# A change to a kernel

A Trainium2 kernel in raw Bass. Each change is traced through the code before it is run; then its result is given, and at the end why.

## The inputs

From the reference program:

~~~python
kernel_name = 'mk_xattn_ffn_d4_seqx_r4_0c9775'
~~~

The reference program's inputs, by name, type and shape:

~~~text
x: float32 [8, 256, 256]
ctx_1024: float32 [8, 256, 256]
L0_xattn_w_q: float32 [256, 256]
L0_xattn_w_kv: float32 [256, 32]
L0_xattn_w_concat: float32 [256, 256]
L0_ffn_gate_w: float32 [16, 256]
L0_ffn_gate_b: float32 [16]
L0_ffn_We1: float32 [16, 256, 128]
L0_ffn_be1: float32 [16, 128]
L0_ffn_We2: float32 [16, 128, 256]
L0_ffn_be2: float32 [16, 256]
L0_ffn_We3: float32 [16, 256, 128]
L0_ffn_be3: float32 [16, 128]
L0_ffn_ws1: float32 [256, 256]
L0_ffn_bs1: float32 [256]
L0_ffn_ws2: float32 [256, 256]
L0_ffn_bs2: float32 [256]
L0_ffn_ws3: float32 [256, 256]
L0_ffn_bs3: float32 [256]
L1_xattn_W_Q: float32 [16, 256, 16]
L1_xattn_W_K: float32 [16, 256, 16]
L1_xattn_W_V: float32 [16, 256, 16]
L1_xattn_g_w: float32 [256, 256]
L1_xattn_g_b: float32 [256]
L1_xattn_out_w: float32 [256, 256]
L1_xattn_out_b: float32 [256]
L1_ffn_gate_w: float32 [256, 8]
L1_ffn_gate_b: float32 [8]
L1_ffn_w1: float32 [8, 256, 1024]
L1_ffn_b1: float32 [8, 1024]
L1_ffn_w2: float32 [8, 1024, 256]
L1_ffn_b2: float32 [8, 256]
L2_xattn_wq: float32 [256, 256]
L2_xattn_bq: float32 [256]
L2_xattn_wk: float32 [256, 256]
L2_xattn_bk: float32 [256]
L2_xattn_wv: float32 [256, 256]
L2_xattn_bv: float32 [256]
L2_xattn_wo: float32 [256, 256]
L2_xattn_bo: float32 [256]
L2_ffn_Wq: float32 [256, 256]
L2_ffn_bq: float32 [256]
L2_ffn_Wk: float32 [256, 256]
L2_ffn_bk: float32 [256]
L2_ffn_Wv: float32 [256, 256]
L2_ffn_bv: float32 [256]
L2_ffn_Wp: float32 [256, 256]
L2_ffn_bp: float32 [256]
L2_ffn_Wr: float32 [15, 256]
L2_ffn_br: float32 [15]
L2_ffn_Ws: float32 [2, 256]
L2_ffn_bs: float32 [2]
L2_ffn_temperature: float32 [16, 1, 1]
L2_ffn_query_embedding: float32 [16, 1, 16]
L3_xattn_Wq: float32 [16, 256, 64]
L3_xattn_Wk: float32 [16, 256, 64]
L3_xattn_Wv: float32 [16, 256, 64]
L3_xattn_Wo: float32 [1024, 256]
L3_ffn_Ws1: float32 [256, 128]
L3_ffn_Ws2: float32 [128, 256]
L3_ffn_W1: float32 [8, 256, 128]
L3_ffn_W2: float32 [8, 128, 256]
L3_ffn_Wr: float32 [256, 8]
~~~

## The kernel

This version passes the check below. Parts that the changes do not touch are left out, as marked.

~~~python
from contextlib import ExitStack
import numpy as np
import concourse.bass as bass
from concourse import mybir
F32 = mybir.dt.float32
BF16 = mybir.dt.bfloat16
F32R = mybir.dt.float32r
I32 = mybir.dt.int32
ALU = mybir.AluOpType
ACT = mybir.ActivationFunctionType
AX = mybir.AxisListType
P = 128
B, S, D = 8, 256, 256
# ... lines 14 to 16 left out
H = 16
# ... lines 18 to 20 left out
        self.bank = {u: i % n for i, u in enumerate(uses)}
# ... lines 22 to 48 left out
        self.bank = {u: i % n for i, (u, _) in enumerate(uses)}
# ... lines 50 to 67 left out
        return self.before(st, next(v for v, _ in self.uses if self.bank[v] == self.bank[u]))
    def per(self, u):
        return self.in_step(Step(DEPTH), self.bank[u])
class Common:
    def __init__(self, nc, ctx, io):
# ... lines 73 to 83 left out
        self.landed = [[ctx.enter_context(nc.semaphore(f"g_landed{layer}_{i}")) for i in range(B)] for layer in range(2)]
        self.moved = [ctx.enter_context(nc.semaphore(f"g_scattered{layer}")) for layer in range(2)]
# ... lines 86 to 97 left out
def load_x(nc, g):
    with ExitStack() as ctx:
        loaded = ctx.enter_context(nc.semaphore("x_loaded"))
        block = ctx.enter_context(nc.Block())
# ... lines 102 to 204 left out
ADDS = {-1: [0, 1], 0: [2, 3], 1: [4, 5], 2: [6, 7]}
NORMS = [[0, 1], [2, 3], [4, 5, 6, 7]]
def with_arrivals(s, step):
    adds = [("arrive", b) for b in ADDS.get(s, [])] + [("factors", b) for b in ADDS.get(s, []) if b in (n[-1] for n in NORMS)]
    gathers = [("gather", b) for b in GATHERS.get(s, [])]
    return gathers + adds + step if s < 0 else gathers + step + adds
def context_first(steps):
    early = [("k", 0), ("v", 0)]
    return [steps[0] + early] + [[u for u in step if u not in early] for step in steps[1:]]
def first_of(b):
    return next(together[0] for together in NORMS if b in together)
def add_to_x(dve, g, b, y):
    xb = g.x[:, bass.ds(b * TT, TT), :]
    op = dve.tensor_tensor(xb, xb, y, ALU.add)
    return op
def next_stats(dve, g, b):
    for t in range(TT):
        i = b * TT + t
# ... lines 223 to 231 left out
class Ring:
    def __init__(self, uses, n):
        self.place = {u: i for i, u in enumerate(uses)}
        self.n = n
    def slot(self, u):
        return self.place[u] % self.n
    def earlier(self, u):
        return self.place[u] // self.n
    def done(self, u):
        return self.place[u] // self.n + 1
def at_least(eng, sem, count):
    if count > 0:
        eng.wait_ge(sem, count)
HEAD_EXTRAS = {0: [("neg1", 3), ("xT", 0), ("weigh3", 4)], 1: [("q", 0), ("out1", 4)],
               2: [("weigh0", 3), ("T0", 4), ("T1", 4)], 3: [("k", 0)], 4: [("neg0", 2), ("weigh1", 3), ("aT", 4)],
               5: [("v", 0), ("out0", 3), ("norm", -1)], 6: [("weigh2", 3)], 7: [("y", 4)]}
ROUTED_EXTRAS = {0: [("neg1", 3), ("xT", 0), ("weigh3", 4), ("y", 5)], 1: [("q", 0), ("out1", 4), ("norm", -1)],
                 2: [("square", 0), ("weigh0", 3), ("T0", 4), ("T1", 4)], 3: [("k", 0), ("sums", 0)],
                 4: [("neg0", 2), ("weigh1", 3), ("aT", 4), ("roots", 0)], 5: [("gate", 4), ("out0", 3)],
                 6: [("weigh2", 3), ("gexp", 4), ("v", 0), ("scale", 0)], 7: [("qT", 0), ("factor", 4)]}
MOVES = [("ctx", -1, (False,)), ("neg1_out", 3, (False, True)), ("q_in", 1, (False,)), ("neg1_in", 3, (False, True)),
         ("k_in", 1, (False, True)), ("q_out", 1, (True,)), ("q_in", 1, (True,)), ("q_out", 0, (False,)),
         ("neg0_out", 2, (False, True)), ("k_out", 0, (False, True)), ("neg0_in", 2, (False, True))]
def head_steps(routed):
    n_b = B * len(routed)
    of_layer = lambda b, which: 0 <= b < n_b and routed[b // B] == which
    steps, moves = [], []
    for s in range(-1, n_b + LOOKAHEAD):
        step = []
        for n in range(H // 2):
            step += [(f"score{n}", s - 3), (f"max{n}", s - 2)]
            for which, extras in ((True, ROUTED_EXTRAS), (False, HEAD_EXTRAS)):
                step += [(what, s - part) for what, part in extras.get(n, []) if of_layer(s - part, which)]
        steps.append([(what, b) for what, b in step if 0 <= b < n_b])
        moves += [(what, s - part) for what, part, kinds in MOVES
                  if 0 <= s - part < n_b and routed[(s - part) // B] in kinds]
    return steps, moves
# ... lines 269 to 273 left out
def attention16(nc, g, name, layers, shared_kv=False, arriving=False):
# ... lines 275 to 279 left out
    scale = 0.25
    bias = not shared_kv
    L = [Layer(i, w, router) for i, (w, router) in enumerate(layers)]
# ... lines 283 to 285 left out
    steps, moves = head_steps([l.router for l in L])
    if arriving:
        steps = context_first([with_arrivals(i - 1, step) for i, step in enumerate(steps)])
    moves = [(what, b) for what, b in moves if not (shared_kv and what in ("k_out", "k_in"))]
    flat = [u for step in steps for u in step]
    small = ("xT", "q", "k", "v", "qT", "neg0", "neg1", "T0", "T1", "aT", "gate", "y")
    gp = Ring([u for u in flat if u[0] in small], 2)
    with ExitStack() as ctx:
        sb = lambda n, s, t=F32: ctx.enter_context(nc.sbuf_tensor(f"{name}_sb_{n}", s, t))
        sems = []
        def sem(n):
            sems.append(ctx.enter_context(nc.semaphore(f"{name}_{n}")))
            return sems[-1]
# ... lines 299 to 319 left out
        oraw = sb("oraw", [P, 4, S])
# ... lines 321 to 327 left out
        if L[-1].router:
# ... lines 329 to 337 left out
            factor = sb("factor", [P, TT])
        ps = lambda n, k: [ctx.enter_context(nc.psum_tensor(f"{name}_{n}{i}", [P, TT, S], F32)) for i in range(k)]
        GP, EX, OT = ps("gp", 2), ps("ex", 2), ps("ot", 2)
        MX = ctx.enter_context(nc.psum_tensor(f"{name}_mx", [P, 2, TT, S], F32))
# ... lines 342 to 350 left out
        k_hi = sem("k_hi")
# ... lines 352 to 357 left out
        gp_full, gp_read = [sem(f"gp_full{i}") for i in range(2)], [sem(f"gp_read{i}") for i in range(2)]
# ... lines 359 to 361 left out
        ot_read = [sem(f"ot_read{i}") for i in range(2)]
        gp_of = lambda what, b: GP[gp.slot((what, b))]
        def free(eng, what, b):
            at_least(eng, gp_read[gp.slot((what, b))], gp.earlier((what, b)))
        def full(eng, what, b):
            eng.wait_ge(gp_full[gp.slot((what, b))], gp.done((what, b)))
        def read(eng, what, b):
            eng.wait_ge(gp_read[gp.slot((what, b))], gp.done((what, b)))
# ... lines 370 to 374 left out
        for i, l in enumerate(L):
# ... lines 376 to 379 left out
            early, late = (first_loads, loads) if i == 0 else (later_loads, later_loads)
# ... lines 381 to 515 left out
        def _(act):
# ... lines 517 to 519 left out
            if L[-1].router:
                act.activation(sp_t[:, 1, :], sp_t[:, 0, :], ACT.Abs).then_inc(act_step, 1)
                act.wait_ge(act_step, 1)
                act.activation(sp_t[:, 1, :], sp_t[:, 1, :], ACT.Exp, scale=-1.0).then_inc(act_step, 1)
                act.wait_ge(act_step, 2)
                act.activation(sp_t[:, 2, :], sp_t[:, 1, :], ACT.Ln, bias=1.0).then_inc(softplus, 1)
            def split_rows(what, b, whole, hi, split, out, biases):
# ... lines 527 to 536 left out
                op.then_inc(gp_read[gp.slot((what, b))], 1)
            for step in steps:
                for what, b in step:
                    bank = gp.slot((what, b)) if (what, b) in gp.place else None
                    if what == "xT":
# ... lines 542 to 544 left out
                        act.activation(xnT[:], GP[bank][:], ACT.Copy).then_inc(gp_read[bank], 1)
# ... lines 546 to 554 left out
                    elif what.startswith("neg") and routed(b):
# ... lines 556 to 559 left out
                        act.activation(negT[:, half_, :], GP[bank][0:8, 0, :], ACT.Copy).then_inc(gp_read[bank], 1)
# ... lines 561 to 563 left out
                    elif what == "k":
# ... lines 565 to 567 left out
                        act.activation(KP[:, b % KB, 0, :], GP[bank][:, 0, :], ACT.Identity, bias=of(b).bk[:, 0:1])\
                           .then_inc(k_hi, 1)
                    elif what.startswith("score"):
                        u = number(what)
                        group = 4 * b + u // 2
# ... lines 573 to 578 left out
                    elif what.startswith("out"):
# ... lines 580 to 583 left out
                        act.activation(oraw[:, 2 * i:2 * i + 2, :], OT[i][:], ACT.Copy).then_inc(ot_read[i], 1)
                    elif what == "aT":
# ... lines 586 to 588 left out
                        act.activation(oT[:], GP[bank][:], ACT.Copy).then_inc(gp_read[bank], 1)
# ... lines 590 to 600 left out
        def _(pe):
# ... lines 602 to 613 left out
            for step in steps:
                for what, b in step:
# ... lines 616 to 618 left out
                    if what == "xT":
                        pe.wait_ge(xn_ready, b + 1)
                        transpose_xn(pe, g, xn, GP[bank]).then_inc(gp_full[bank], 1)
                    elif what == "q":
# ... lines 623 to 625 left out
                        op.then_inc(gp_full[bank], 1)
                    elif what == "qT":
                        pe.wait_ge(q_scaled, b - of(b).first + 1)
                        transpose_xn(pe, g, qtm, GP[bank]).then_inc(gp_full[bank], 1)
                    elif what == "k":
# ... lines 631 to 635 left out
                        features("k", b, of(b).wk, 1 if shared_kv else KD, xnT if routed(b) else kvT2[:, b % 2])\
                            .then_inc(gp_full[bank], 1)
                    elif what == "v":
                        has_weights(pe, b)
                        tokens("v", b, xnT if routed(b) else kvT2[:, b % 2], of(b).wv, VH * 16).then_inc(gp_full[bank], 1)
# ... lines 641 to 657 left out
                    elif what.startswith("neg"):
# ... lines 659 to 663 left out
                        op.then_inc(gp_full[bank], 1)
# ... lines 665 to 690 left out
                    elif what in ("T0", "T1"):
                        t = number(what)
                        for i in range(2):
                            pe.wait_ge(ot_read[i], b + 1)
# ... lines 695 to 697 left out
                        op.then_inc(gp_full[bank], 1)
                    elif what == "aT":
                        for t in range(TT):
                            read(pe, f"T{t}", b)
                        transpose_xn(pe, g, otm, GP[bank]).then_inc(gp_full[bank], 1)
                    elif what == "gate":
                        read(pe, "aT", b)
                        tokens("gate", b, oT, wr, H + 1).then_inc(gp_full[bank], 1)
                    elif what == "y":
                        read(pe, "aT", b)
                        tokens("y", b, oT, of(b).wo, D).then_inc(gp_full[bank], 1)
        @block.vector
        def _(dve):
# ... lines 711 to 725 left out
            def bias_q(b):
# ... lines 727 to 730 left out
                dve.tensor_tensor(qtm[:], GP[bank][:], over_tokens(bqt), ALU.add).then_inc(gp_read[bank], 1)
# ... lines 732 to 744 left out
            def gate_logits(b):
# ... lines 746 to 748 left out
                dve.tensor_tensor(lg[:, :, 0:H + 1], GP[bank][:, :, 0:H + 1],
                                  br[:].rearrange("p (a n) -> p a n", a=1).broadcast_to([P, TT, H + 1]), ALU.add)\
                   .then_inc(gp_read[bank], 1)
# ... lines 752 to 759 left out
            def gate_factor(b):
# ... lines 761 to 773 left out
                dve.tensor_tensor(factor[:], sm[:, :, 5], sm[:, :, 6], ALU.add)
# ... lines 775 to 777 left out
            for step in steps:
                for what, b in step:
# ... lines 780 to 784 left out
                    elif what == "norm" and arriving and b < B:
                        if b >= 1:
                            full(dve, "xT", b - 1)
# ... lines 788 to 794 left out
                    elif what == "scale":
                        scale_q(b)
                    elif what == "k" and shared_kv:
                        dve.wait_ge(k_hi, b + 1)
# ... lines 799 to 801 left out
                        op.then_inc(gp_read[bank], 1)
                    elif what == "v":
# ... lines 804 to 816 left out
                        op.then_inc(gp_read[bank], 1)
# ... lines 818 to 822 left out
                    elif what.startswith("neg") and not routed(b):
# ... lines 824 to 827 left out
                        dve.tensor_copy(negT[:, half_, :], GP[bank][0:8, 0, :]).then_inc(gp_read[bank], 1)
                    elif what in ("T0", "T1"):
# ... lines 830 to 836 left out
                        dve.tensor_tensor(otm[:, t, :].rearrange("p (h d) -> p h d", d=16), heads[:, :, 0:16],
                                          rden[:, t, :].rearrange("p (h a) -> p h a", a=1).broadcast_to([P, H, 16]),
                                          ALU.mult).then_inc(gp_read[bank], 1)
                    elif what == "gate":
                        gate_logits(b)
                    elif what == "factor":
                        gate_factor(b)
                    elif what == "y":
# ... lines 845 to 847 left out
                        if routed(b):
                            for t in range(TT):
                                xt = g.x[:, b % B * TT + t, :]
                                op = dve.scalar_tensor_tensor(out=xt, in0=GP[bank][:, t, :], scalar=factor[:, t:t + 1], in1=xt,
                                                              op0=ALU.mult, op1=ALU.add)
                        else:
                            op = add_to_x(dve, g, b % B, GP[bank][:])
                        op.then_inc(gp_read[bank], 1)
                        dve.drain()
                        next_stats(dve, g, b % B).then_inc(stats_ready, 1)
            dve.drain()
WIDE_ORDER = [("max0", 1), ("max1", 1), ("weigh6", 2), ("weigh7", 2), ("xT", 0),
              ("max2", 1), ("max3", 1), ("q0", 0), ("q1", 0),
              ("max4", 1), ("max5", 1), ("neg0", 1), ("y", 2),
              ("max6", 1), ("max7", 1), ("kv", 0), ("q2", 0), ("q3", 0), ("k0", 0), ("neg1", 1),
              ("score0", 1), ("score1", 1), ("k1", 0), ("k2", 0),
              ("score2", 1), ("score3", 1), ("weigh0", 1), ("k3", 0), ("weigh1", 1),
              ("score4", 1), ("score5", 1), ("weigh2", 1), ("v0", 0), ("weigh3", 1), ("v1", 0),
              ("score6", 1), ("score7", 1), ("weigh4", 1), ("v2", 0), ("norm", -1), ("weigh5", 1), ("v3", 0)]
def attention64(nc, g, name, w):
    io = g.io
    hd, C = 64, 8
    scale = 0.125
    steps = [[(what, s - part) for what, part in WIDE_ORDER if 0 <= s - part < B] for s in range(-1, B + 2)]
    flat = [u for step in steps for u in step]
    small = ("xT", "y", "neg0", "neg1") + tuple(f"{a}{i}" for a in "qkv" for i in range(4))
    gp = Ring([u for u in flat if u[0] in small], 2)
    scr = Ring([u for u in flat if u[0].startswith(("max", "score"))], 2)
    otr = Ring([u for u in flat if u[0].startswith("weigh")], 2)
    prr = Ring([u for u in flat if u[0].startswith("score")], 3)
    lor = Ring([u for u in flat if u[0] in small and u[0][0] in "qk"], 2)
    with ExitStack() as ctx:
        sb = lambda n, s, t=F32: ctx.enter_context(nc.sbuf_tensor(f"{name}_sb_{n}", s, t))
        sems = []
        def sem(n):
            sems.append(ctx.enter_context(nc.semaphore(f"{name}_{n}")))
            return sems[-1]
        both = lambda n, s: (sb(f"{n}_hi", s, F32R), sb(f"{n}_lo", s, F32R))
# ... lines 886 to 891 left out
        kv, kvT = sb("kv", [P, 2, KD, S]), both("kvT", [P, KD, S])
# ... lines 893 to 895 left out
        v2 = sb("v", [P, 2, TT, H, hd])
# ... lines 897 to 902 left out
        GP = [ctx.enter_context(nc.psum_tensor(f"{name}_gp{i}", [P, 2, S], F32)) for i in range(2)]
        SC = [ctx.enter_context(nc.psum_tensor(f"{name}_sc{i}", [P, 2, TT, S], F32)) for i in range(2)]
        OT = [ctx.enter_context(nc.psum_tensor(f"{name}_ot{i}", [P, 2, S], F32)) for i in range(2)]
# ... lines 906 to 913 left out
        gp_full, gp_read = [sem(f"gp_full{i}") for i in range(2)], [sem(f"gp_read{i}") for i in range(2)]
        sc_full, sc_read = [sem(f"sc_full{i}") for i in range(2)], [sem(f"sc_read{i}") for i in range(2)]
        ot_full, ot_read = [sem(f"ot_full{i}") for i in range(2)], [sem(f"ot_read{i}") for i in range(2)]
# ... lines 917 to 921 left out
        landing = {"q": v2[:, 0].rearrange("p t h d -> p (t h d)"), "k": v2[:, 1].rearrange("p t h d -> p (t h d)"),
# ... lines 923 to 931 left out
        block = ctx.enter_context(nc.Block())
        @block.sync
        def _(sp):
            def load_context(b):
                if b >= 2:
                    sp.wait_ge(kv_split, b - 1)
                sp.dma_start(kv[:, b % 2], io["ctxT"][b].rearrange("(k p) s -> p k s", p=P)).then_inc(kv_in[b % 2], 16)
# ... lines 939 to 947 left out
        def _(pool):
            pool.memset(ones[:], 1.0).then_inc(fixed, 1)
            for step in steps:
                for what, b in step:
                    a, i = what[0], number(what) if what[-1].isdigit() else 0
                    if what == "kv":
                        pool.wait_ge(kv_rounded, b + 1)
                        pool.tensor_tensor(kvT[1][:], kv[:, b % 2], kvT[0][:].bitcast(F32), ALU.subtract).then_inc(kv_split, 1)
                    elif what in small and a in "qk":
                        done(pool, gp_read, gp, (what, b))
                        if b >= 2:
                            done(pool, sc_full, scr, ("score7", b - 2))
# ... lines 960 to 971 left out
        def _(act):
            norm_sqrt(act, g, sqrt_in, sqrt_out)
            def round_weights(a):
                act.wait_ge(w_in[a], 16)
                act.activation(wgt[a][0][:], w_whole[a], ACT.Copy).then_inc(w_rounded[a], 1)
            round_weights("q")
            for step in steps:
                for what, b in step:
                    a, i = what[0], number(what) if what[-1].isdigit() else 0
                    bank = gp.slot((what, b)) if what in small else None
                    if what == "xT":
                        if b >= 1:
                            done(act, gp_full, gp, ("q3", b - 1))
                        done(act, gp_full, gp, (what, b))
                        act.activation(xnT[0][:], GP[bank][:], ACT.Copy).then_inc(x_rounded, 1)
                        if b == 0:
                            round_weights("k")
                    elif what == "kv":
# ... lines 990 to 992 left out
                        act.activation(kvT[0][:], kv[:, b % 2], ACT.Copy).then_inc(kv_rounded, 1)
                        if b == 0:
                            round_weights("v")
                    elif what in small and a in "qk":
# ... lines 997 to 1001 left out
                        act.activation(hi[a][:, b % 2, 2 * i:2 * i + 2, :], GP[bank][:], ACT.Copy)\
                           .then_inc(gp_read[bank], 1)
# ... lines 1004 to 1016 left out
        def _(pe):
            def features(u, a, n0, rhs):
# ... lines 1019 to 1023 left out
                op.then_inc(gp_full[gp.slot(u)], 1)
            def tokens(u, lhs, n0):
# ... lines 1026 to 1030 left out
                op.then_inc(gp_full[gp.slot(u)], 1)
            def row_scores(u, i, b):
# ... lines 1033 to 1039 left out
                for t in range(TT):
                    for half in range(2):
                        k0 = half * (P // 2)
# ... lines 1043 to 1072 left out
            for step in steps:
                for what, b in step:
# ... lines 1075 to 1078 left out
                    if what == "xT":
                        pe.wait_ge(xn_ready, b + 1)
                        transpose_xn(pe, g, xn, GP[gp.slot(u)]).then_inc(gp_full[gp.slot(u)], 1)
# ... lines 1082 to 1105 left out
                    elif what.startswith("neg"):
# ... lines 1107 to 1111 left out
                        op.then_inc(gp_full[bank], 1)
                    elif what.startswith("score"):
# ... lines 1114 to 1117 left out
                        if i % 4 == 0:
                            done(pe, gp_read, gp, (f"neg{i // 4}", b))
                        free(pe, sc_read, scr, u)
                        scores(u, i, b)
                    elif what.startswith("weigh"):
                        if i == 0:
                            for last in (2, 3):
                                done(pe, gp_read, gp, (f"v{last}", b))
# ... lines 1126 to 1128 left out
                        free(pe, ot_read, otr, u)
                        weigh(u, i, b)
                    elif what == "y":
                        for last in (6, 7):
                            done(pe, ot_read, otr, (f"weigh{last}", b))
# ... lines 1134 to 1140 left out
                        op.then_inc(gp_full[bank], 1)
        @block.vector
        def _(dve):
# ... lines 1144 to 1153 left out
            for step in steps:
                for what, b in step:
                    u = (what, b)
                    a, i = what[0], number(what) if what[-1].isdigit() else 0
                    bank = gp.slot(u) if what in small else None
                    if what == "norm":
                        if b >= 1:
                            done(dve, gp_full, gp, ("xT", b - 1))
# ... lines 1162 to 1164 left out
                    elif what == "xT":
                        dve.wait_ge(x_rounded, b + 1)
                        dve.tensor_tensor(xnT[1][:], GP[bank][:], xnT[0][:].bitcast(F32), ALU.subtract).then_inc(gp_read[bank], 1)
# ... lines 1168 to 1170 left out
                    elif what in small and a == "v":
                        done(dve, gp_full, gp, u)
                        if b >= 2:
                            done(dve, ot_full, otr, ("weigh7", b - 2))
                        for t in range(TT):
                            op = dve.tensor_copy(v2[:, b % 2, t, 4 * i:4 * i + 4, :].rearrange("p h d -> p (h d)"),
                                                 GP[bank][:, t, :])
                        op.then_inc(gp_read[bank], 1)
# ... lines 1179 to 1185 left out
                    elif what.startswith("neg"):
                        done(dve, gp_full, gp, u)
                        if b >= 1:
                            done(dve, sc_full, scr, ("score7", b - 1))
                        for at in (0, 64):
                            op = dve.tensor_copy(negT[at:at + 8, i, :], GP[bank][0:8, 0, :])
                        op.then_inc(gp_read[bank], 1)
                    elif what.startswith("weigh"):
                        n = otr.slot(u)
                        done(dve, ot_full, otr, u)
                        if i == 0 and b >= 1:
                            done(dve, gp_full, gp, ("y", b - 1))
                        dve.reciprocal(rden[:, n], OT[n][:, 1, :])
# ... lines 1199 to 1201 left out
                        dve.tensor_tensor(dst, halves(OT[n][:, 0, :]), halves(rden[:, n]), ALU.mult).then_inc(ot_read[n], 1)
                    elif what == "y":
                        done(dve, gp_full, gp, u)
                        add_to_x(dve, g, b, GP[bank][:]).then_inc(gp_read[bank], 1)
# ... lines 1206 to 1219 left out
        dve.drain()
def root(eng, out, square, inverse, half):
    eng.tensor_tensor(half, inverse, inverse, ALU.mult)
    eng.drain()
    eng.tensor_tensor(half, half, square, ALU.mult)
    eng.drain()
    eng.tensor_scalar(half, half, -0.5, 1.5, ALU.mult, ALU.add)
    eng.drain()
    eng.tensor_tensor(out, inverse, half, ALU.mult)
    eng.drain()
RETENTION_ORDER = [("score0", 2), ("score1", 2), ("xT", 0), ("weigh3", 3), ("q", 0),
                   ("score2", 2), ("score3", 2), ("weigh0", 2), ("norm", -1), ("k", 0), ("aT", 4), ("qr", 0),
                   ("score4", 2), ("score5", 2), ("q_hi", 0), ("weigh1", 2), ("T0", 3), ("T1", 3), ("kr", 0),
                   ("score6", 2), ("score7", 2), ("k_hi", 0), ("weigh2", 2), ("group", 3), ("v", 0), ("g", 0),
                   ("y", 4), ("silu", 0)]
RETENTION_MOVES = [("ctx", -1), ("q_in", 1), ("k_in", 1), ("q_out", 0), ("k_out", 0)]
def retention16(nc, g, name, w, arriving=False):
    io = g.io
    R = 48
    span = range(-1, B + 5)
    steps = [[(what, s - part) for what, part in RETENTION_ORDER if 0 <= s - part < B] for s in span]
    if arriving:
        steps = context_first([with_arrivals(s, step) for s, step in zip(span, steps)])
# ... lines 1243 to 1249 stand in the diff
        def sem(n):
            sems.append(ctx.enter_context(nc.semaphore(f"{name}_{n}")))
            return sems[-1]
        wq, wk, wv, wg, wo = (sb(n, [P, KD, D]) for n in ("wq", "wk", "wv", "wg", "wo"))
        turn = sb("turn", [P, P])
        tables = sb("tables", [P, 4, KD, S])
# ... lines 1256 to 1265 left out
        v3 = sb("v", [P, 3, TT, H, 32])
        sim = sb("sim", [P, 3, 4, TT, S])
        oraw = sb("oraw", [P, 2, 4, S])
        ret, sq = sb("ret", [P, TT, D]), sb("sq", [P, TT, D])
        gn = sb("gn", [P, 4, TT * H])
        gz = sb("gz", [P, TT, D])
        gate = sb("gate", [P, 5, TT, D])
# ... lines 1273 to 1281 stand in the diff
        xn_ready, x_biased = sem("xn_ready"), sem("x_biased")
        turned, hi_ready, split = ({a: sem(f"{n}_{a}") for a in "qk"} for n in ("turned", "hi_ready", "split"))
        out = {a: [sem(f"{a}_out{i}") for i in range(2)] for a in "qk"}
# ... lines 1285 to 1291 stand in the diff
        def free(eng, what, b):
            at_least(eng, gp_read[gp.slot((what, b))], gp.earlier((what, b)))
        def full(eng, what, b):
            eng.wait_ge(gp_full[gp.slot((what, b))], gp.done((what, b)))
        def read(eng, what, b):
            eng.wait_ge(gp_read[gp.slot((what, b))], gp.done((what, b)))
        scored = lambda eng, b: eng.wait_ge(sc_full[1], 4 * (b + 1))
# ... lines 1299 to 1306 left out
        block = ctx.enter_context(nc.Block())
# ... lines 1308 to 1340 left out
        def _(pool):
            for step in steps:
                for what, b in step:
                    if what == "gather":
                        rows_in_flight.gather(pool, g, b)
                    elif what in ("q_hi", "k_hi"):
# ... lines 1347 to 1366 left out
        def _(act):
# ... lines 1368 to 1370 left out
            for step in steps:
                for what, b in step:
                    bank = gp.slot((what, b)) if what in small else None
                    if what == "xT":
                        if b >= 1:
                            full(act, "g", b - 1)
                        full(act, "xT", b)
                        act.activation(xnT[:], GP[bank][:], ACT.Copy).then_inc(gp_read[bank], 1)
                    elif what in ("q", "k"):
# ... lines 1380 to 1382 left out
                        act.activation(raw[what][:], GP[bank][:], ACT.Copy).then_inc(gp_read[bank], 1)
                    elif what in ("q_hi", "k_hi"):
# ... lines 1385 to 1389 left out
                        act.activation(parts[a][:, 0], whole[a][:], ACT.Copy).then_inc(hi_ready[a], 1)
                    elif what == "v":
# ... lines 1392 to 1394 left out
                        act.activation(v3[:, b % 3, :, :, 0:16], GP[bank][:].rearrange("p t (h d) -> p t h d", d=16), ACT.Copy)\
                           .then_inc(gp_read[bank], 1)
                    elif what == "silu":
# ... lines 1398 to 1401 left out
                    elif what.startswith("score"):
                        u = number(what)
                        group = 4 * b + u // 2
                        if u % 2 == 0:
                            at_least(act, weighed, group - 2)
                        act.wait_ge(sc_full[u % 2], 4 * b + u // 2 + 1)
                        dst, src = sim[:, group % 3, 2 * (u % 2):2 * (u % 2) + 2], SC[u % 2]
                        act.activation(dst[:, :, 0, :], src[:, :, 0, :], ACT.Copy)
                        act.activation(dst[:, :, 1, P:S], src[:, :, 1, P:S], ACT.Copy).then_inc(sc_read[u % 2], 1)
                    elif what.startswith("weigh"):
                        c = number(what)
# ... lines 1413 to 1419 stand in the diff
                        if b >= 1:
                            act.wait_ge(ret_ready, b)
                        act.activation(per_dim(sq[:, t, :]), turned_heads(bank), ACT.Square).then_inc(squared, 1)
                    elif what == "aT":
                        if b >= 1:
                            full(act, "y", b - 1)
                        full(act, "aT", b)
                        act.activation(aT[:], GP[bank][:], ACT.Copy).then_inc(gp_read[bank], 1)
        @block.tensor
        def _(pe):
# ... lines 1430 to 1443 left out
            for step in steps:
                for what, b in step:
                    bank = None
                    if what in small:
                        bank = gp.slot((what, b))
                        free(pe, what, b)
                    if what == "xT":
                        pe.wait_ge(xn_ready, b + 1)
                        transpose_xn(pe, g, xn, GP[bank]).then_inc(gp_full[bank], 1)
                    elif what == "q":
                        read(pe, "xT", b)
                        features("q", b, wq, xnT).then_inc(gp_full[bank], 1)
                    elif what == "k":
                        pe.wait_ge(kv_in[b % 2], 16 * (b // 2 + 1))
                        features("k", b, wk, kvT2[:, b % 2]).then_inc(gp_full[bank], 1)
                    elif what in ("qr", "kr"):
# ... lines 1460 to 1462 left out
                        op.then_inc(gp_full[bank], 1)
                    elif what == "v":
                        if b == 0:
                            pe.wait_ge(centred, 1)
                        tokens("v", b, kvT2[:, b % 2], wv).then_inc(gp_full[bank], 1)
                    elif what == "g":
                        tokens("g", b, xnT, wg).then_inc(gp_full[bank], 1)
# ... lines 1470 to 1479 left out
                                               rows["q"][at:at + R, b % 2, u, t * P:S], start=True, stop=True)
                        op.then_inc(sc_full[u % 2], 1)
                    elif what.startswith("weigh"):
                        c = number(what)
                        pe.wait_ge(masked, 8 * b + 2 * c + 2)
                        if c == 0:
                            read(pe, "v", b)
# ... lines 1487 to 1493 stand in the diff
                        t = number(what)
                        for i in range(2):
                            pe.wait_ge(ot_read[i], 2 * b + 2)
                        flat_out = GP[bank][:].rearrange("p a n -> p (a n)")
                        for c in range(4):
                            op = pe.transpose(flat_out[:, c * P:(c + 1) * P], oraw[:, b % 2, c, t * P:(t + 1) * P], g.ident[:])
                        op.then_inc(gp_full[bank], 1)
                    elif what == "aT":
                        pe.wait_ge(ret_ready, b + 1)
                        transpose_xn(pe, g, ret, GP[bank]).then_inc(gp_full[bank], 1)
                    elif what == "y":
                        read(pe, "aT", b)
                        tokens("y", b, aT, wo).then_inc(gp_full[bank], 1)
        @block.vector
        def _(dve):
# ... lines 1509 to 1512 left out
            dve.memset(v3[:, :, :, :, 16:32], 0.0).then_inc(fixed, 1)
# ... lines 1514 to 1520 left out
            def rotate(what, b):
# ... lines 1522 to 1525 left out
                dve.tensor_tensor(part[:, 1], GP[gp.slot((what, b))][:], tables[:, 2 * i + 1], ALU.mult)\
                   .then_inc(gp_read[gp.slot((what, b))], 1)
# ... lines 1528 to 1532 left out
            def group(b):
# ... lines 1534 to 1539 left out
            for step in steps:
                for what, b in step:
                    bank = gp.slot((what, b)) if what in small else None
# ... lines 1543 to 1546 left out
                    elif what in ("qr", "kr"):
                        rotate(what, b)
                    elif what == "g":
# ... lines 1550 to 1552 left out
                        dve.tensor_tensor(gz[:], GP[bank][:], gb[:].rearrange("p (a n) -> p a n", a=1)
                                          .broadcast_to([P, TT, D]), ALU.add).then_inc(gp_read[bank], 1)
                        dve.drain()
                        dve.sem_inc(gate_z, 1)
                    elif what in ("T0", "T1"):
# ... lines 1558 to 1564 left out
                        dve.tensor_tensor(per_dim(ret[:, t, :]), turned_heads(bank), per_dim(gate[:, b % 5, t, :]), ALU.mult)\
                           .then_inc(gp_read[bank], 1)
                    elif what == "norm":
                        if b >= 1:
                            full(dve, "xT", b - 1)
# ... lines 1570 to 1573 left out
                    elif what == "group":
                        group(b)
                    elif what == "y":
                        full(dve, "y", b)
                        dve.wait_ge(x_biased, b + 1)
                        add_to_x(dve, g, b, GP[bank][:]).then_inc(gp_read[bank], 1)
# ... lines 1580 to 1582 left out
def truncated_experts(nc, g, name, w):
# ... lines 1584 to 1586 left out
    with ExitStack() as ctx:
        sb = lambda n, s, t=F32: ctx.enter_context(nc.sbuf_tensor(f"{name}_sb_{n}", s, t))
        sems, from_one = [], []
        def sem(n, one=False):
            s = ctx.enter_context(nc.semaphore(f"{name}_{n}"))
            (from_one if one else sems).append(s)
            return s
# ... lines 1594 to 1605 left out
        ps = lambda n: ctx.enter_context(nc.psum_tensor(f"{name}_{n}", [P, 2, S], F32))
        GP, HB, YB, CB = ([ps(f"{n}{i}") for i in range(2)] for n in ("gp", "hb", "yb", "cb"))
# ... lines 1608 to 1621 left out
        with nc.Block() as block:
# ... lines 1623 to 1631 left out
            def _(act):
                norm_sqrt(act, g, sqrt_in, sqrt_out)
                for b in range(B):
                    act.wait_ge(xn_turned, b + 1)
                    act.activation(xnT[:, :, b * S:(b + 1) * S], GP[b % 2][:], ACT.Copy).then_inc(xnT_ready, 1)
# ... lines 1637 to 1813 left out
def sorted_gated_experts(nc, g, name, w):
    io = g.io
    E, G, SH = 16, 4, 2
    NS = 48
# ... lines 1818 to 1820 left out
    ST = NT
    with ExitStack() as ctx:
        sb = lambda n, s, t=F32: ctx.enter_context(nc.sbuf_tensor(f"{name}_sb_{n}", s, t))
        sems, from_one = [], []
        def sem(n, one=False):
            s = ctx.enter_context(nc.semaphore(f"{name}_{n}"))
            (from_one if one else sems).append(s)
            return s
# ... lines 1829 to 1838 left out
        earlier = sb("earlier", [P, E, E])
        descending = sb("descending", [P, E])
        steps = sb("steps", [P, ST])
# ... lines 1842 to 1849 left out
        both = sb("both", [P, NT, E])
# ... lines 1851 to 1861 left out
        ps = lambda n: ctx.enter_context(nc.psum_tensor(f"{name}_{n}", [P, 2, S], F32))
        GP, HB, YB = [ps("gp0"), ps("gp1")], [ps("hb0"), ps("hb1")], [ps("yb0"), ps("yb1")]
# ... lines 1864 to 1942 left out
        def _(act):
            norm_sqrt(act, g, sqrt_in, sqrt_out)
            for b in range(B + 1):
                if b < B:
                    act.wait_ge(xn_turned, b + 1)
                    act.activation(xnT[:, :, b * S:(b + 1) * S], GP[b % 2][:], ACT.Copy).then_inc(xnT_ready, 1)
                if b:
                    act.wait_ge(lgT_full, b)
                    act.activation(lgT[:, (b - 1) % 2], LT[(b - 1) % 2], ACT.Copy).then_inc(lgT_copied, 1)
# ... lines 1952 to 1966 left out
            def work(first, last):
                for what, p in slot_steps(first, last):
                    q = p % PAIRS
                    if what == "turn":
                        act.wait_ge(turned[q], nth(p))
                        act.activation(xsT[:, ring(p)], GP[p % 2][:], ACT.Copy).then_inc(xT_ready[q], 1)
# ... lines 1973 to 1986 left out
        def _(pe):
# ... lines 1988 to 2027 left out
            flat = both[:].rearrange("p t e -> p (t e)")
            pe.matmul(CT[:, 0, :], before_p[:], flat, start=True, stop=True)
            pe.matmul(CT[:, 1, :], ones[:], flat, start=True, stop=True).then_inc(counted, 1)
# ... lines 2031 to 2209 left out
def sorted_experts(nc, g, name, w):
# ... lines 2211 to 2213 left out
    NS = 24
    U = 4
    WROW = KD * F + FC * D + FC
    with ExitStack() as ctx:
        sb = lambda n, s, t=F32: ctx.enter_context(nc.sbuf_tensor(f"{name}_sb_{n}", s, t))
        sems, from_one = [], []
        def sem(n, one=False):
            s = ctx.enter_context(nc.semaphore(f"{name}_{n}"))
            (from_one if one else sems).append(s)
            return s
# ... lines 2224 to 2229 left out
        earlier = sb("earlier", [P, H, H])
        steps = sb("steps", [P, NS])
# ... lines 2232 to 2259 left out
        GP = [ctx.enter_context(nc.psum_tensor(f"{name}_gp{i}", [P, 2, S], F32)) for i in range(2)]
# ... lines 2261 to 2327 left out
        def _(act):
            norm_sqrt(act, g, sqrt_in, sqrt_out)
            for b in range(B + 1):
                if b < B:
                    act.wait_ge(xn_turned, b + 1)
                    act.activation(xnT[:, :, b * S:(b + 1) * S], GP[b % 2][:], ACT.Copy).then_inc(xnT_ready, 1)
                if b:
                    act.wait_ge(lgT_full, b)
                    act.activation(lgT[:, (b - 1) % 2], LT[(b - 1) % 2], ACT.Copy).then_inc(lgT_copied, 1)
            act.wait_ge(shifted, 1)
            act.activation(sc[:], lg[:], ACT.Exp).then_inc(exp_ready, 1)
            def turn(i):
                for pair in ((0, 1), (2, 3)):
                    for j in pair:
                        act.wait_ge(turned[j], i + 2)
                        act.activation(xsT[:, j], GP[j % 2][:, :, 0:P], ACT.Copy).then_inc(xT_ready[j], 1)
# ... lines 2344 to 2353 left out
        def _(pe):
# ... lines 2355 to 2376 left out
            flat = win[:].rearrange("p t e -> p (t e)")
            pe.matmul(HB[0][0][:, 0, :], before_p[:], flat, start=True, stop=True)
            pe.matmul(HB[0][1][:, 0, :], ones[:], flat, start=True, stop=True).then_inc(counted, 1)
# ... lines 2380 to 2504 left out
def store_x(nc, g):
    with ExitStack() as ctx:
        stored = ctx.enter_context(nc.semaphore("x_stored"))
# ... lines 2508 to 2573 left out
    E, I = 16, 128
# ... lines 2575 to 2661 left out
~~~

## The check

Each version is built for the chip and then run in the instruction-level simulator with its race detector on. The run must end, and the outputs must be finite and agree with the reference within bounds. A version can fail by a data race, a semaphore race, a deadlock, NaN or inf, wrong values, a read of memory that it has not written, or a refusal by the build. The simulator fills memory that was never written with NaN and refuses most reads of bytes that still belong to an earlier tile.

## Change 1, to the kernel above

~~~diff
--- before.py
+++ after.py
@@ -1243,7 +1243,7 @@
     moves = [(what, s - part) for s in span for what, part in RETENTION_MOVES if 0 <= s - part < B]
     flat = [u for step in steps for u in step]
     small = ("xT", "q", "k", "qr", "kr", "v", "g", "T0", "T1", "aT", "y")
-    gp = Ring([u for u in flat if u[0] in small], 2)
+    gp = Ring([u for u in flat if u[0] in small], 3)
     with ExitStack() as ctx:
         sb = lambda n, s, t=F32: ctx.enter_context(nc.sbuf_tensor(f"{name}_sb_{n}", s, t))
         sems = []
@@ -1273,9 +1273,9 @@
         aT = sb("aT", [P, KD, S])
         if arriving:
             rows_in_flight, arrived_ln = Arrival(sb, sem, g.landed[0], 0), sb("arrived_ln", [P, 6, 4 * TT])
-        GP = [ctx.enter_context(nc.psum_tensor(f"{name}_gp{i}", [P, 2, S], F32)) for i in range(2)]
+        GP = [ctx.enter_context(nc.psum_tensor(f"{name}_gp{i}", [P, 2, S], F32)) for i in range(3)]
         SC = [ctx.enter_context(nc.psum_tensor(f"{name}_sc{i}", [P, 2, TT, S], F32)) for i in range(2)]
-        OT = [ctx.enter_context(nc.psum_tensor(f"{name}_ot{i}", [P, 2, S], F32)) for i in range(2)]
+        OT = ctx.enter_context(nc.psum_tensor(f"{name}_ot", [P, 2, S], F32))
         weights_in = sem("weights_in")
         kv_in = [sem(f"kv_in{i}") for i in range(2)]
         sqrt_in, sqrt_out, fixed = sem("sqrt_in"), sem("sqrt_out"), sem("fixed")
@@ -1285,7 +1285,7 @@
         into = {a: [sem(f"{a}_in{i}") for i in range(2)] for a in "qk"}
         gate_z, gate_ready = sem("gate_z"), sem("gate_ready")
         centred, squared, ret_ready = sem("centred"), sem("squared"), sem("ret_ready")
-        gp_full, gp_read = [sem(f"gp_full{i}") for i in range(2)], [sem(f"gp_read{i}") for i in range(2)]
+        gp_full, gp_read = [sem(f"gp_full{i}") for i in range(3)], [sem(f"gp_read{i}") for i in range(3)]
         sc_full, sc_read = [sem(f"sc_full{i}") for i in range(2)], [sem(f"sc_read{i}") for i in range(2)]
         masked, weighed = sem("masked"), sem("weighed")
         ot_read = [sem(f"ot_read{i}") for i in range(2)]
@@ -1413,7 +1413,7 @@
                         act.wait_ge(weighed, 4 * b + c + 1)
                         if c == 0 and b >= 2:
                             full(act, "T1", b - 2)
-                        act.activation(oraw[:, b % 2, c, :], OT[c % 2][:, 0, :], ACT.Copy).then_inc(ot_read[c % 2], 1)
+                        act.activation(oraw[:, b % 2, c, :], OT[:, c % 2, :], ACT.Copy).then_inc(ot_read[c % 2], 1)
                     elif what in ("T0", "T1"):
                         t = number(what)
                         full(act, what, b)
@@ -1487,7 +1487,7 @@
                         at_least(pe, ot_read[c % 2], 2 * b + c // 2)
                         for t in range(TT):
                             for j in range(4):
-                                op = pe.matmul(OT[c % 2][32 * j:32 * j + 32, 0, t * P:S], v3[:, b % 3, t, 4 * c + j, :],
+                                op = pe.matmul(OT[32 * j:32 * j + 32, c % 2, t * P:S], v3[:, b % 3, t, 4 * c + j, :],
                                                sim[:, (4 * b + c) % 3, j, t, t * P:S], start=(t == 0), stop=(t == TT - 1))
                         op.then_inc(weighed, 1)
                     elif what in ("T0", "T1"):
~~~

### Trace

1. Hunks, in order.
 - 1246: the `gp` ring goes from 2 to 3, changing `slot`, `earlier` and `done` for every small unit of `retention16`.
 - 1276-1278: `GP` becomes three tensors [P,2,S] F32. `OT` becomes one tensor [P,2,S] instead of a list of two.
 - 1288: `gp_full` and `gp_read` get three semaphores each.
 - 1416: ACT reads `OT[:, c % 2, :]` into `oraw`.
 - 1490: PE writes `OT[32 * j:32 * j + 32, c % 2, t * P:S]`.

2. PSUM space. [P,2,S] F32 is 2*256*4 = 2048 bytes, one bank. `SC` has 2*2*256*4 = 4096 bytes per tensor, so 4 banks for two. Before: 2+4+2 = 8 banks. After: 3+4+1 = 8 banks. It fits exactly. Each half of `OT` is 1 KiB, and both halves now lie in one bank.

3. Ring of 3 by hand, without arrivals. Step s=0 places xT0, q0, k0, qr0, kr0, v0, g0 at 0..6. Step 1 holds 7..13. Step 2 holds xT2=14, q2=15, k2=16, qr2=17. k2 has slot 1 and `earlier` 5; the previous user of slot 1 is place 13, g1. qr2 has slot 2, `earlier` 5, and its previous user is place 14, xT2. `free` on PE waits `gp_read[slot] >= earlier`, and the printed readers increment `gp_read` through `bank` or `gp.slot`, so the counts follow the ring. The printed semaphore lists have three entries. The uses in lines 1256-1265, 1460-1462 and 1522-1532 are left out and remain unseen.

4. Do PE's two `OT` halves disturb each other's accumulation? For one c, the t=0 matmuls use `start=(t == 0)` over 0:256, in quadrants j=0..3; t=1 adds on 128:256 with no start. The start of c=1 clears written-bits of the whole bank, but PE has already issued all of c=0, matmuls complete in program order, and clearing bits leaves data. Unit c=2 starts afresh on half 0. So the sums are right, and no value fault arises here.

5. Do the same bytes have an owner? c=0 and c=2 share half 0: `at_least(pe, ot_read[c % 2], 2 * b + c // 2)` gives `ot_read[0] >= 2b+1` for c=2, the copy of c=0. For weigh0 of b+1 it is 2b+2, the copy of c=2. Half 1 is alike. Byte reuse is guarded.

6. Is the bank guarded? Unit c=0 at b=0 is copied by ACT after `act.wait_ge(weighed, 1)`, and increments `ot_read[0]`. PE's c=1 waits on `ot_read[1]` for 0, which `at_least` skips, and on `masked >= 4`. Neither names `ot_read[0]`. Then PE may write `OT[:,1,:]` while ACT reads `OT[:,0,:]`: same bank, all four quadrants. The Trainium skill's PSUM page says a TensorE write and a ScalarE read in one bank and quadrant collide even on disjoint columns, and that guarding must go by bank and quadrant.

7. Does another path order them? In `RETENTION_ORDER`, PE issues weigh0, k, aT, qr, score4, score5, weigh1. ACT issues score2, score3, weigh0, k, aT, score4, score5, q_hi, weigh1. For weigh1 PE needs:
 - `masked >= 4`: two increments per group, covering scores 0..3, which ACT copies before its weigh0. The masking engine's lines are left out, but those units precede weigh0 in the list.
 - score4 and score5: their bank release comes, by the index, from the copies of score2 and score3, also before ACT's weigh0; lines 1470-1479 are left out.
 - k2: g1's read, by DVE. qr2: xT2's read, by ACT earlier in the step.
 None follows ACT's weigh0 copy. In the steady step s=4 the small order is xT, q, k, aT, qr. There aT's release is xT's read and qr's is q's read; with two slots qr would have waited for k's read, which ACT does after weigh0. The third slot removes that incidental order.

8. The other pairs are alike. PE's weigh2 waits for `ot_read[0] >= 2b+1` but not for the c=1 copy; weigh3 waits for the c=1 copy but not for the c=2 copy. T0 and T1 wait on both `ot_read` counts at 2b+2, which closes their reads of `oraw`.

9. Operand legality: `OT[32j:32j+32, c % 2, ...]` starts at 0/32/64/96, has at most 256 columns inside one bank; ACT's [P,256] read has the shape of its destination. Nothing is refused there, and every read byte is written by its own c before.

10. Weighing. Accumulation, byte reuse and capacity close. What remains is PE's next weigh against ACT's copy of the previous one in the shared bank, first met at weigh1 of b=0, with no printed wait between them. The forecast is a race report of the PSUM bank-conflict kind. The residual doubt is an unseen wait, or a detector that looks at bytes alone.

Verdict before the run: it fails with a data race (chance of passing: 14 in 100).

### Result

The version failed with a data race.

~~~text
PsumBankConflict: PSUM bank conflict (core 0): PE WRITE(a1_ot) and the earlier Activation READ(a1_ot) both use PSUM bank 7, partitions 0-31, and nothing orders them: the earlier instruction is Activation instruction #356 and engine PE is only synchronized with Activation instructions through #355.
Prior Instruction I-7101 : ACT Activation wait:S[a1_weighed]>=1 out=[dt.float32@a1_sb_oraw_set:[[2048, 128], [1, 256]]] in=[dt.float32@a1_ot_set:[[512, 128], [1, 256]], 0, 1, 0] func=ActivationFunctionType.Copy  update:S[a1_ot_read0]++1
Current Instruction I-7713 :  PE Matmult wait:S[a1_masked]>=4 out=[dt.float32@a1_ot_set+256:[[512, 32], [1, 256]]] in=[dt.float32@a1_sb_sim_set+2048:[[6144, 128], [1, 256]], dt.float32@a1_sb_v_set+128:[[3072, 128], [1, 32]]] start_tensor_calc=True stop_tensor_calc=False tile_size=(128, 32) tile_position=(0, 0) 
~~~

## Trying a fix

Step 6 found this fault: `a1_ot` is the single `OT` in bank 7. Activation #356, with update `a1_ot_read0`, is the weigh0 copy; PE's write at `a1_ot_set+256`, waiting for `a1_masked` 4, is weigh1, and PE's knowledge stops at #355.

~~~diff
--- before.py
+++ after.py
@@ -1486,4 +1486,5 @@
                             read(pe, "v", b)
                         at_least(pe, ot_read[c % 2], 2 * b + c // 2)
+                        at_least(pe, ot_read[1 - c % 2], 2 * b + (c + 1) // 2)
                         for t in range(TT):
                             for j in range(4):
~~~

The added counts for c=0..3 are 2b, 2b+1, 2b+1 and 2b+2 on the other half's semaphore, each naming the copy of the preceding weigh. That copy stands earlier in both engines' lists, so no cycle appears in the printed waits. PSUM stays at 8 banks. The remaining risk is a left-out line that relied on the two-slot `gp` ring for its order, which the early stop could have hidden; passing is likely. Chance of passing: 84 in 100.

The patched version passed the check.

The pass confirms that ordering each weigh after the preceding copy closes the fault, and no lost two-slot order showed; the ring of three was tested only with the rest, and the patched version was not run on a chip. It cures the fault and gives up the overlap of PE's weigh with ACT's copy of the preceding half. The older wait, kept beside it, is implied by ACT's list order.

## Why change 1 failed

The deciding rule is in the check's report and in the Trainium skill's PSUM page: a TensorE write and a ScalarE read in one bank and quadrant collide even at disjoint columns, so guarding goes by bank and quadrant. Before the change each parity of `OT` had its own bank, and the `ot_read[c % 2]` wait covered it.

A run on a chip would go wrong if the two overlap in time: the skill page gives error 1004 and wrong data read (not run).

The trace in hindsight. The forecast before the first run was right, and step 6 decided it. Step 7's search for another path is borne out by the report, which settles its doubts about the unprinted masking and score lines. The lost order in that step concerns s=4 to s=7, the steps that hold both aT and qr; at b=0 two slots would have tied qr2 only to q2's read, which ACT does before weigh0.

Step 8's "The other pairs are alike" is too wide. From s=5 to s=7, xT reuses the slot of the previous step's v (order v, g, y, xT). ACT copies v after weigh2, so PE's weigh3 there follows the weigh2 copy even without the added wait. For b=0, xT3 is place 21 and follows kr2 at place 18, so weigh3 lacks that order (not run). The patched version orders every such pair directly and does not lean on the ring.

Step 3 counts lines 1526 and 1527 among the unseen ones, but they are printed and release the bank through `gp.slot`.

To carry over. When two PSUM tensors with separate release semaphores are merged into one bank, check that any two accesses by different engines that share a quadrant of it are ordered, by a direct wait or by another path, as each TensorE write here must be after the other half's pending ScalarE read, because the hazard goes by bank and quadrant, not by bytes.
